# A change to a kernel

A Trainium2 kernel in Tile for eight cores. Each change is traced through the code before it is run; then its result is given, and at the end why.

## The inputs

From the reference program:

~~~python
kernel_name = 'mk_vit_tower_d1_tok_img768_r4_8f8e4e'
~~~

The reference program's inputs, by name, type and shape, before any split over the cores:

~~~text
x: bfloat16 [64, 3, 224, 224]
L0_tok_W: bfloat16 [192, 768]
L0_tok_b: bfloat16 [192]
L0_attn_qkv_w: bfloat16 [576, 192]
L0_attn_proj_w: bfloat16 [192, 192]
L0_attn_proj_b: bfloat16 [192]
L0_attn_rpe_w: bfloat16 [16, 8]
L0_ffn_w_fc_sh: bfloat16 [192, 192]
L0_ffn_w_proj_sh: bfloat16 [192, 192]
L0_ffn_w1: bfloat16 [8, 192, 192]
L0_ffn_w2: bfloat16 [8, 192, 192]
L0_ffn_router_w: bfloat16 [8, 192]
L0_ffn_balance_bias: bfloat16 [8]
~~~

## The kernel

This version passes the check below.

~~~python
from contextlib import ExitStack
import numpy as np
import ml_dtypes
import concourse.bass as bass
from concourse import bass_isa
import concourse.tile as tile
from concourse import mybir
BF = mybir.dt.bfloat16
F32 = mybir.dt.float32
ACT = mybir.ActivationFunctionType
ALU = mybir.AluOpType
AX = mybir.AxisListType
NPBF = ml_dtypes.bfloat16
def input_shard_spec():
    return {"x": (("core_a", "core_b", "hbm"), None, None, None)}
def _buckets():
    al, be, ga = 1.9, 3.8, 15.2
    hgt = 14
    co = np.stack(np.meshgrid(np.arange(hgt), np.arange(hgt), indexing="ij"), -1).reshape(-1, 2).astype(np.float64)
    d = np.round(np.sqrt(((co[:, None] - co[None]) ** 2).sum(-1)))
    li = np.minimum(np.round(al + np.log(np.maximum(d, 1e-9) / al) / np.log(ga / al) * (be - al)), be).astype(np.int64)
    b = np.where(d <= al, np.round(d).astype(np.int64), li)
    return b - b.min()
def _consts():
    bk = _buckets()
    assert bk.max() == 3
    perm = np.array([ph * 14 + pw for pw in range(14) for ph in range(14)])
    bk = bk[perm][:, perm]
    mask = np.zeros((126, 2, 196), np.float32)
    bc = np.zeros((126, 5, 196), np.float32)
    for m in range(3):
        for rm in range(3):
            for ph in range(14):
                p = m * 42 + rm * 14 + ph
                for pw in range(14):
                    if pw % 3 == rm:
                        mask[p, :, pw * 14 + ph] = 1.0
                for b in range(5):
                    pw = 3 * b + rm
                    if pw < 14:
                        bc[p, b] = bk[pw * 14 + ph] == m
    return mask.astype(NPBF), bc.astype(NPBF)
BLK = {0: [(0, 42), (42, 42), (84, 42), (126, 42), (168, 28)], 1: [None, None, (84, 42), (126, 42), (168, 28)]}
JT = [(0, 128), (128, 68)]
CH = [(0, 4), (4, 3)]
LIMIT = 128
def reserve(busy, t, d):
    k = 0
    while k < len(busy) and busy[k][0] < t + d:
        t = max(t, busy[k][1])
        k += 1
    while k > 0 and busy[k - 1][0] > t:
        k -= 1
    busy.insert(k, (t, t + d))
    del busy[:-40]
    return t
class Plan:
    def __init__(self):
        self.items = []
    def add(self, fn, pe=0.0, post=(), deps=(), prio=0, ring=None, mode="f", nr=1, rel=None):
        it = dict(fn=fn, pe=pe, post=post, deps=[d for d in deps if d is not None], prio=prio, ring=ring, mode=mode, nr=nr, rel=rel, done=None, n=len(self.items))
        self.items.append(it)
        return it
    def run(self, rings, filler=None):
        pe, eng = 0.0, {}
        slots = {k: [0.0] * n for k, n in rings.items()}
        mode = "f"
        left = list(self.items)
        while left:
            best = None
            for it in left:
                if any(d["done"] is None for d in it["deps"]):
                    continue
                st = max([pe] + [d["done"] for d in it["deps"]])
                if it["ring"]:
                    st = max(st, slots[it["ring"]][it["nr"] - 1])
                key = (st if st > pe + 60 else pe, it["prio"], it["n"])
                if best is None or key < best[0]:
                    best = (key, it, st)
            _, it, st = best
            left.remove(it)
            if filler and it["pe"]:
                d = 430 if pe < 5000 else 240
                while st - pe > d + 300:
                    filler()
                    pe += d
            it["fn"]()
            if it["pe"]:
                if filler and not it["ring"] and it["mode"] == "r":
                    filler = None
                if it["mode"] != mode:
                    st += 110
                    mode = it["mode"]
                pe = st + it["pe"]
                t = pe
            else:
                t = st
            free = None
            for k, (e, d) in enumerate(it["post"]):
                t = reserve(eng.setdefault(e, []), t + 130, d) + d
                if it["rel"] == k + 1:
                    free = t
            if free is None:
                free = t
            it["done"] = t + (130 if it["post"] else 0)
            if it["ring"]:
                sl = slots[it["ring"]]
                del sl[:it["nr"]]
                sl += [free + 60] * it["nr"]
        return pe
def kernel(tc, ins, outs):
    nc = tc.nc
    x = ins["x"]
    out = outs[0]
    maskN, bcN = _consts()
    maskD = nc.inline_tensor(maskN.reshape(126, 392), name="maskD")
    bcD = nc.inline_tensor(bcN.reshape(126, 980), name="bcD")
    idD = nc.inline_tensor(np.eye(128, dtype=np.float32).astype(NPBF), name="idD")
    with (
        tc.sbuf_pool(name="const", bufs=1) as cp,
        tc.sbuf_pool(name="big", bufs=1) as bp,
        tc.sbuf_pool(name="work", bufs=2) as wp,
        tc.psum_pool(name="ps_s", bufs=1) as ps_s,
        tc.psum_pool(name="ps_a", bufs=1) as ps_a,
        tc.psum_pool(name="ps_m", bufs=3) as ps_m,
        ExitStack() as ctx,
    ):
        ep_ctx = tc.sbuf_pool(name="early", bufs=1)
        ep = ep_ctx.__enter__()
        LP = {}
        warm = cp.tile([1, 1], F32, name="warm")
        nc.vector.memset(warm[:], 0.0)
        nc.scalar.activation(warm[:], warm[:], ACT.Exp)
        xt = ep.tile([120, 3, 16, 224], BF, name="xt")
        xv = x[:, :, :, :].rearrange("n c (ph py) w -> n ph c (py w)", py=16)
        def load_x_(ns):
            for n in ns:
                r0 = 64 * (n // 4) + 14 * (n % 4)
                nc.sync.dma_start(out=xt[r0:r0 + 14].rearrange("p c a b -> p c (a b)"), in_=xv[n])
        load_x_(range(4))
        ident = cp.tile([128, 128], BF, name="ident")
        nc.gpsimd.dma_start(out=ident[:], in_=idD[:, :])
        W = cp.tile([96, 2, 768], BF, name="W")
        nc.sync.dma_start(out=W[:], in_=ins["L0_tok_W"][:, :].rearrange("(a p) k -> p a k", p=96))
        tokb = cp.tile([128, 192], BF, name="tokb")
        nc.vector.memset(tokb[:], 0.0)
        nc.scalar.dma_start(out=tokb[0:1, :], in_=ins["L0_tok_b"][:].unsqueeze(0))
        one0 = cp.tile([128, 112], BF, name="one0")
        nc.vector.memset(one0[:], 0.0)
        nc.vector.memset(one0[0:1, :], 1.0)
        qkvw = cp.tile([96, 6, 192], BF, name="qkvw")
        nc.sync.dma_start(out=qkvw[:], in_=ins["L0_attn_qkv_w"][:, :].rearrange("(a p) k -> p a k", p=96))
        load_x_(range(4, 8))
        rpe = cp.tile([128, 8], BF, name="rpe")
        nc.vector.memset(rpe[:], 0.0)
        for r in range(4):
            nc.scalar.dma_start(out=rpe[32 * r:32 * r + 16, :], in_=ins["L0_attn_rpe_w"][:, :])
        maskS = cp.tile([126, 2, 196], BF, name="maskS")
        nc.sync.dma_start(out=maskS[:].rearrange("p a b -> p (a b)"), in_=maskD[:, :])
        bcS = cp.tile([126, 5, 196], BF, name="bcS")
        nc.sync.dma_start(out=bcS[:].rearrange("p a b -> p (a b)"), in_=bcD[:, :])
        pw_ = cp.tile([96, 2, 192], BF, name="pw_")
        nc.sync.dma_start(out=pw_[:], in_=ins["L0_attn_proj_w"][:, :].rearrange("(a p) k -> p a k", p=96))
        rw = cp.tile([8, 192], BF, name="rw")
        nc.sync.dma_start(out=rw[:], in_=ins["L0_ffn_router_w"][:, :])
        bb = cp.tile([112, 8], BF, name="bb")
        nc.sync.dma_start(out=bb[:], in_=ins["L0_ffn_balance_bias"][:].unsqueeze(0).to_broadcast([112, 8]))
        w1 = cp.tile([96, 2, 1536], BF, name="w1")
        w1v = ins["L0_ffn_w1"][:, :, :].rearrange("e (a p) h -> p a e h", a=2)
        for a in range(2):
            nc.sync.dma_start(out=w1[:, a].rearrange("p (e h) -> p e h", e=8), in_=w1v[:, a])
        w2 = cp.tile([128, 12, 192], BF, name="w2")
        nc.sync.dma_start(out=w2[:], in_=ins["L0_ffn_w2"][:, :, :].rearrange("e h c -> (e h) c").rearrange("(p k) c -> p k c", k=12))
        wf = cp.tile([96, 2, 192], BF, name="wf")
        nc.sync.dma_start(out=wf[:], in_=ins["L0_ffn_w_fc_sh"][:, :].rearrange("(a p) k -> p a k", a=2))
        wq = cp.tile([96, 2, 192], BF, name="wq")
        nc.sync.dma_start(out=wq[:], in_=ins["L0_ffn_w_proj_sh"][:, :].rearrange("(a p) k -> p a k", a=2))
        ones1 = cp.tile([128, 1], BF, name="ones1")
        nc.vector.memset(ones1[:], 1.0)
        mhalf = cp.tile([112, 1], F32, name="mhalf")
        nc.vector.memset(mhalf[:], -0.5)
        WT = cp.tile([128, 6, 192], BF, name="WT")
        wqk = cp.tile([96, 2, 2, 12, 32], BF, name="wqk")
        nc.vector.memset(wqk[:], 0.0)
        wv = cp.tile([96, 2, 192], BF, name="wv")
        wp_ = cp.tile([97, 2, 192], BF, name="wp_")
        rwT = cp.tile([96, 2, 8], BF, name="rwT")
        rr = cp.tile([128, 3, 42], BF, name="rr")
        nc.sync.dma_start(out=wp_[96:97, 1, :], in_=ins["L0_attn_proj_b"][:].unsqueeze(0))
        zero = cp.tile([128, 512], BF, name="zero")
        nc.vector.memset(zero[:], 0.0)
        wps = ps_s.tile([128, 512], F32, tag="s0", name="wps")
        def warm_pe():
            nc.tensor.matmul(wps[:], lhsT=zero[:, 0:128], rhs=zero[:], start=True, stop=True)
        pl = Plan()
        add = pl.add
        cpy = {"A": nc.scalar.copy, "V": nc.vector.tensor_copy, "G": nc.gpsimd.tensor_copy}
        def wt(k):
            def f():
                pt = ps_m.tile([128, 2, 96], BF, tag="mm", name="pt")
                for a in range(2):
                    nc.tensor.transpose(pt[:, a, :], W[:, a, k * 128:(k + 1) * 128], ident[0:96, 0:96])
                cpy["A" if k % 2 else "V"](WT[:, k, :], pt[:].rearrange("p a b -> p (a b)"))
            return f
        load_x = add(lambda: None, post=[("dma", 6800)])
        load_x2 = add(lambda: None, post=[("dma4", 12800)])
        load_q = add(lambda: None, post=[("dma2", 9300)])
        load_w = add(lambda: None, post=[("dma3", 8200)])
        WTi = [add(wt(k), pe=160, post=[("A" if k % 2 else "V", 260)], ring="mm", prio=-2, deps=[load_w]) for k in range(6)]
        def qkvprep(a):
            def f():
                pt = ps_m.tile([96, 2, 96], BF, tag="mm", name="pt2")
                for s in range(2):
                    nc.tensor.transpose(pt[:, s, :], qkvw[:, a, s * 96:(s + 1) * 96], ident[0:96, 0:96])
                if a < 4:
                  with tc.issue_after(H["last", "V"].ins):
                    dst = wqk[:, :, a // 2, (a % 2) * 6:(a % 2) * 6 + 6, 0:16]
                    src = pt[:].rearrange("p s (h d) -> p s h d", d=16)
                    if a < 2:
                        nc.vector.tensor_scalar_mul(dst, src, 0.25)
                    else:
                        nc.vector.tensor_copy(dst, src)
                else:
                    nc.scalar.copy(wv[:, :, (a - 4) * 96:(a - 3) * 96], pt[:])
            return f
        def rrprep():
            with tc.issue_after(H["last", "G"].ins):
                nc.gpsimd.tensor_tensor(
                    rr[:], rpe[:, 0:3].unsqueeze(2).to_broadcast([128, 3, 42]),
                    rpe[:, 3:4].unsqueeze(2).to_broadcast([128, 3, 42]), ALU.subtract,
                )
        def projprep(a):
            def f():
                pt = ps_m.tile([96, 2, 96], BF, tag="mm", name="pt3")
                for s in range(2):
                    nc.tensor.transpose(pt[:, s, :], pw_[:, a, s * 96:(s + 1) * 96], ident[0:96, 0:96])
                nc.vector.tensor_copy(wp_[0:96, :, a * 96:(a + 1) * 96], pt[:])
            return f
        def rwprep():
            pt = ps_m.tile([96, 2, 8], BF, tag="mm", name="pt4")
            for s in range(2):
                nc.tensor.transpose(pt[:, s, :], rw[:, s * 96:(s + 1) * 96], ident[0:8, 0:8])
            nc.vector.tensor_copy(rwT[:], pt[:])
        pT = [ep.tile([128, 6, 7, 2, 56], BF, name="pT%d" % f) for f in range(2)]
        xr = ep.tile([120, 3, 14, 16, 16], BF, name="xr")
        def ln(src, hn, stat_src=None):
            st = wp.tile([112, 6], F32, tag="st", name="st", bufs=4)
            mv = wp.tile([112, 2], F32, tag="mv", name="mv", bufs=4)
            rs = wp.tile([112, 1], F32, tag="rs", name="rs", bufs=4)
            nc.vector.bn_stats(st[:], src if stat_src is None else stat_src)
            nc.vector.bn_aggr(mv[:], st[:])
            nc.vector.tensor_scalar_add(mv[:, 1:2], mv[:, 1:2], 1e-5)
            nc.gpsimd.tensor_tensor(rs[:], mv[:, 1:2], mhalf[:], ALU.pow)
            nc.vector.tensor_scalar(hn[:], src, mv[:, 0:1], rs[:], op0=ALU.subtract, op1=ALU.mult)
        LNP = [("V", 270), ("V", 280), ("V", 180), ("G", 250), ("V", 270)]
        H = {}
        QKVW, RR = [], []
        def build_a(hf, prio):
            b0 = 64 * hf
            copies, PT = {}, []
            for c in range(3):
                for g in range(2):
                    e = "VAVGAV"[c * 2 + g] if hf == 0 else "GVGAGG"[c * 2 + g]
                    def cf(c=c, g=g, e=e):
                        src = xt[b0:b0 + 56, c, :, g * 112:g * 112 + 112].rearrange("p y (w q) -> p w y q", q=16)
                        H["last", e] = cpy[e](xr[b0:b0 + 56, c, 7 * g:7 * g + 7], src)
                    copies[c, g] = add(cf, post=[(e, {"V": 1000, "A": 1600, "G": 1650}[e])], deps=[load_x] if hf == 0 else [load_x2] if e == "G" else [load_x2, H[0]["embeds"][-1]], prio=prio - 3)
            for c in range(3):
                for g in range(2):
                    for u in range(2):
                        e = "A" if u == 0 else "V"
                        def tf(c=c, g=g, u=u, e=e):
                            pt = ps_m.tile([128, 7, 56], BF, tag="mm", name="ptp")
                            for w in range(7):
                                nc.tensor.transpose(
                                    pt[:, w, :],
                                    xr[b0:b0 + 56, c, g * 7 + w, u * 8:u * 8 + 8, :].rearrange("p a b -> p (a b)"),
                                    ident[b0:b0 + 56, b0:b0 + 56],
                                )
                            cpy[e](pT[hf][:, c * 2 + u, :, g, :], pt[:])
                        PT.append(add(tf, pe=330, post=[(e, 430)], deps=[copies[c, g], H[0]["first"] if hf else None], ring="mm", prio=prio, mode="x"))
            if hf == 0:
                QKVW[:] = [add(qkvprep(a), pe=120, post=[("V" if a < 4 else "A", 280)], ring="mm", prio=prio + 0.5, deps=[load_q] + PT) for a in range(6)]
                RR.append(add(rrprep, post=[("G", 300)], prio=prio + 0.5, deps=[load_q] + PT))
            h = bp.tile([112, 7, 192], F32, tag="h%d" % hf, name="h")
            hT = bp.tile([97, 2, 4, 14, 14], BF, tag="hT%d" % hf, name="hT")
            HT = []
            for t in range(7):
                box = {}
                def ef(t=t, box=box):
                    pm = ps_m.tile([112, 192], F32, tag="mm", name="pm")
                    for k in range(6):
                        nc.tensor.matmul(
                            pm[:], lhsT=pT[hf][:, k, t].rearrange("p g a -> p (g a)"), rhs=WT[:, k, :],
                            start=(k == 0), stop=False,
                        )
                    nc.tensor.matmul(pm[:], lhsT=one0[:], rhs=tokb[:], start=False, stop=True)
                    nc.scalar.copy(h[:, t, :], pm[:])
                    box["hn"] = wp.tile([112, 192], BF, tag="hn%d" % hf, name="hn", bufs=7)
                    ln(h[:, t, :], box["hn"], pm[:])
                em = add(ef, pe=650, post=LNP[1:], rel=1, deps=PT + WTi, ring="mm", prio=prio + 1)
                def hf_(t=t, box=box):
                    pt = ps_m.tile([96, 2, 112], BF, tag="mm", name="pth")
                    for s in range(2):
                        nc.tensor.transpose(pt[:, s, :], box["hn"][:, s * 96:(s + 1) * 96], ident[0:112, 0:112])
                    for half in range(2):
                        nc.scalar.copy(
                            hT[0:96, :, :, 7 * half + t, :],
                            pt[:, :, 56 * half:56 * half + 56].rearrange("p s (i a) -> p s i a", i=4),
                        )
                HT.append(add(hf_, pe=130, post=[("A", 150), ("A", 150)], deps=[em], ring="mm", prio=prio))
            hTf = hT[0:96].rearrange("p s i a b -> p s (i a b)")
            qT = bp.tile([128, 3, 784], BF, tag="qT%d" % hf, name="qT")
            kT = bp.tile([128, 3, 784], BF, tag="kT%d" % hf, name="kT")
            QKV = {}
            V = bp.tile([128, 4, 2, 12, 17], BF, tag="V%d" % hf, name="v")
            nc.gpsimd.memset(V[:, :, :, :, 16:17].rearrange("p a b h d -> p (a b h) d"), 1.0)
            for n in range(2):
                ns = slice(n * 392, n * 392 + 392)
                for m in range(3):
                    for qk, dst in ((0, qT), (1, kT)):
                        def qf(n=n, ns=ns, m=m, qk=qk, dst=dst):
                            pm = ps_m.tile([128, 392], F32, tag="mm", name="pmq")
                            for s in range(2):
                                nc.tensor.matmul(
                                    pm[:], lhsT=wqk[:, s, qk, 4 * m:4 * m + 4, :].rearrange("p a b -> p (a b)"),
                                    rhs=hTf[:, s, ns], start=(s == 0), stop=(s == 1),
                                )
                            cpy["A" if qk == 0 else "V"](dst[:, m, ns], pm[:])
                        QKV[n, m, qk] = add(qf, pe=400, post=[("A", 390) if qk == 0 else ("V", 480)], deps=HT + QKVW, ring="mm", prio=prio + (0 if n == 0 else 1.2))
                for i in (2 * n, 2 * n + 1):
                    for jt, (j0, jn) in enumerate(JT):
                        def vf(i=i, jt=jt, j0=j0, jn=jn):
                            pm = ps_m.tile([128, 192], F32, tag="mm", name="pmv")
                            js = slice(i * 196 + j0, i * 196 + j0 + jn)
                            for s in range(2):
                                nc.tensor.matmul(pm[0:jn], lhsT=hTf[:, s, js], rhs=wv[:, s, :], start=(s == 0), stop=(s == 1))
                            nc.scalar.copy(V[0:jn, i, jt, :, 0:16], pm[0:jn].rearrange("p (h d) -> p h d", d=16))
                        QKV[i, jt] = add(vf, pe=210, post=[("A", 220)], deps=HT + QKVW, ring="mm", prio=prio + (0.5 if n == 0 else 1.4))
            aN = bp.tile([128, 2, 4, 192], BF, tag="aN%d" % hf, name="aN")
            H[hf] = dict(h=h, qT=qT, kT=kT, V=V, aN=aN, QKV=QKV, embeds=HT, first=QKV[0, 1])
        def build_attn(hf, prio):
            qT, kT, V, aN, QKV = (H[hf][k] for k in ("qT", "kT", "V", "aN", "QKV"))
            units = []
            for pr in range(2):
                a, b = 2 * pr, 2 * pr + 1
                units += [[(a, 0), (a, 1)], [(b, 0), (b, 1)], [(a, 2), (b, 2)]]
            D = {}
            rzA = bp.tile([128, 2, 6, 2, 4], F32, tag="rz%d" % hf, name="rz")
            nc.gpsimd.memset(rzA[:], 1.0)
            def lrep(u, rs_):
                if u not in D:
                    D[u] = wp.tile([126, 4, 2, 196], BF, tag="D", name="D")
                for r in rs_:
                    pl_ = ps_m.tile([128, 2, 196], F32, tag="mm", name="pl")
                    for s, (i, m) in enumerate(units[u]):
                        nc.tensor.matmul(
                            pl_[0:126, s, :], lhsT=rr[32 * r:32 * r + 32].rearrange("p a b -> p (a b)"),
                            rhs=qT[32 * r:32 * r + 32, m, i * 196:i * 196 + 196], start=True, stop=True,
                        )
                    nc.vector.tensor_tensor(D[u][:, r], pl_[0:126], maskS[:], ALU.mult)
            def av_(u, P):
                av = ps_a.tile([128, 2, 2, 4, 17], F32, tag="av", name="av")
                for s, (i, m) in enumerate(units[u]):
                    for r in range(4):
                        hd = 4 * m + r
                        for it, (i0, n_) in enumerate(JT):
                            for jt, (j0, jn) in enumerate(JT):
                                nc.tensor.matmul(
                                    av[0:n_, it, s, r, :], lhsT=P[jt][0:jn, r, s, i0:i0 + n_],
                                    rhs=V[0:jn, i, jt, hd, :], start=(jt == 0), stop=(jt == 1),
                                )
                (i0_, m0), (i1_, m1) = units[u]
                for it, (_, n_) in enumerate(JT):
                    rz = rzA[:, it, u]
                    nc.vector.reciprocal(rz[0:n_], av[0:n_, it, :, :, 16])
                    if i0_ == i1_:
                        dst = aN[0:n_, it, i0_, 64 * m0:64 * m0 + 128].rearrange("p (s r d) -> p s r d", s=2, d=16)
                    else:
                        dst = aN[0:n_, it, i0_:i1_ + 1, 64 * m0:64 * m0 + 64].rearrange("p s (r d) -> p s r d", d=16)
                    nc.vector.tensor_tensor(
                        dst, av[0:n_, it, :, :, 0:16], rz[0:n_].unsqueeze(3).to_broadcast([n_, 2, 4, 16]), ALU.mult,
                    )
            def qk_(u, jt, S):
                j0, jn = JT[jt]
                for r in range(4):
                    S.append(ps_s.tile([128, 2, 196], F32, tag="s%d" % r, name="S"))
                for s, (i, m) in enumerate(units[u]):
                    for r in range(4):
                        nc.tensor.matmul(
                            S[r][0:jn, s, :], lhsT=kT[32 * r:32 * r + 32, m, i * 196 + j0:i * 196 + j0 + jn],
                            rhs=qT[32 * r:32 * r + 32, m, i * 196:i * 196 + 196],
                            start=(s == 0), stop=False, skip_group_check=True,
                        )
            def be_(u, jt, S, P):
                j0, jn = JT[jt]
                Pj = wp.tile([128, 4, 2, 196], BF, tag="P%d" % jt, name="P")
                blks = [(bi, bk) for bi, bk in enumerate(BLK[jt]) if bk]
                for r in range(4):
                    for bi, (b0, bn) in blks:
                        nc.tensor.matmul(
                            S[r][0:jn, :, b0:b0 + bn], lhsT=bcS[:, bi, j0:j0 + jn],
                            rhs=D[u][:, r, :, b0:b0 + bn], start=False, stop=(bi == 4), skip_group_check=True,
                        )
                    nc.scalar.activation(Pj[0:jn, r], S[r][0:jn], ACT.Exp)
                P[jt] = Pj
            def need(u, kinds):
                d = []
                for i, m in units[u]:
                    if "qk" in kinds:
                        d += [QKV[i // 2, m, 0], QKV[i // 2, m, 1]]
                    if "q" in kinds:
                        d += [QKV[i // 2, m, 0]]
                    if "v" in kinds:
                        d += [QKV[i, 0], QKV[i, 1]]
                return d
            nu = len(units)
            L = {}
            def add_l(u, rs_, deps, pr):
                L[u, rs_] = add(lambda: lrep(u, rs_), pe=230, post=[("V", 480), ("V", 480)], deps=deps + RR, ring="mm", nr=2, prio=pr, mode="r")
            AVI = list(H[0]["AVI"]) if hf else []
            npre = len(AVI)
            add_l(0, (0, 1), need(0, "q") + [H[0]["lastq"] if hf else None], prio)
            add_l(0, (2, 3), need(0, "q") + [L[0, (0, 1)]], prio)
            prev_be = H[0].get("be") if hf else None
            for u in range(nu):
                P = {}
                bes = []
                for jt in range(2):
                    S = []
                    q_ = add(lambda u=u, jt=jt, S=S: qk_(u, jt, S), pe=230, deps=need(u, ["qk"]) + [prev_be], prio=prio + u * 0.01, mode="r")
                    H[hf]["lastq"] = q_
                    if u + 1 < nu:
                        add_l(u + 1, (0, 1) if jt == 0 else (2, 3), need(u + 1, "q") + [q_], prio + u * 0.01)
                    nb = 5 if jt == 0 else 3
                    prev_be = add(
                        lambda u=u, jt=jt, S=S, P=P: be_(u, jt, S, P), pe=4 * nb * 43,
                        post=[("A", 380)] * 2 if jt == 0 else [("A", 380)] * 3, deps=[q_, L[u, (0, 1)], L[u, (2, 3)]] + (AVI[npre + u - 2:npre + u - 1] if npre + u >= 2 else []), prio=prio + u * 0.01,
                    )
                    bes.append(prev_be)
                AVI.append(add(lambda u=u, P=P: av_(u, P), pe=1000, post=[("V", 600)], deps=bes + need(u, "v") + AVI[-1:], prio=prio + u * 0.01 + 0.005))
            flag = {}
            def check():
                ok = wp.tile([128, 96], F32, tag="ok", name="ok", bufs=1)
                okp = wp.tile([128, 1], BF, tag="okp", name="okp", bufs=1)
                rzf = rzA[:].rearrange("p a b c d -> p (a b c d)")
                nc.vector.tensor_scalar(ok[:], rzf, 1e-25, None, op0=ALU.is_ge)
                nc.vector.scalar_tensor_tensor(ok[:], rzf, 1e15, ok[:], ALU.is_le, ALU.mult)
                nc.vector.tensor_reduce(okp[:], ok[:], AX.X, ALU.min)
                flag["p"] = okp
            def count():
                pc = ps_m.tile([128, 1], F32, tag="mm", name="pc")
                nc.tensor.matmul(pc[0:1, :], lhsT=flag["p"][:], rhs=ones1[:], start=True, stop=True)
                fl = bp.tile([1, 1], mybir.dt.int32, tag="fl%d" % hf, name="fl")
                nc.vector.tensor_copy(fl[:], pc[0:1, :])
                flag["t"] = fl
            def redo():
                v = nc.values_load(flag["t"][0:1, 0:1], min_val=0, max_val=128)
                with tc.If(v < LIMIT, preferred_fallthrough_block=False):
                    with tc.For_i(0, 4) as i:
                        with tc.For_i(0, 3) as m:
                            redo_one(i, m)
            def redo_one(i, m):
                Df = wp.tile([126, 4, 196], BF, tag="Df", name="Df", bufs=1)
                P = [wp.tile([128, 4, 196], BF, tag="Pf%d" % jt, name="Pf", bufs=1) for jt in range(2)]
                qf = wp.tile([128, 196], BF, tag="qf", name="qf", bufs=1)
                kf = wp.tile([128, 196], BF, tag="kf", name="kf", bufs=1)
                nc.vector.tensor_copy(qf[:], qT[:].rearrange("p m i -> p (m i)")[:, bass.ds(m * 784 + i * 196, 196)])
                nc.vector.tensor_copy(kf[:], kT[:].rearrange("p m i -> p (m i)")[:, bass.ds(m * 784 + i * 196, 196)])
                for r in range(4):
                    pl_ = ps_m.tile([128, 196], F32, tag="mm", name="plf")
                    nc.tensor.matmul(
                        pl_[0:126], lhsT=rr[32 * r:32 * r + 32].rearrange("p a b -> p (a b)"),
                        rhs=qf[32 * r:32 * r + 32, :], start=True, stop=True,
                    )
                    nc.vector.tensor_tensor(Df[:, r], pl_[0:126], maskS[:, 0], ALU.mult)
                for r in range(4):
                    T = [wp.tile([128, 196], F32, tag="T%d" % jt, name="T", bufs=1) for jt in range(2)]
                    M = wp.tile([128, 196], F32, tag="M", name="M", bufs=1)
                    nc.vector.memset(T[1][:], -3.0e38)
                    for jt, (j0, jn) in enumerate(JT):
                        S = ps_m.tile([128, 196], F32, tag="mm", name="Sf")
                        nc.tensor.matmul(
                            S[0:jn], lhsT=kf[32 * r:32 * r + 32, j0:j0 + jn],
                            rhs=qf[32 * r:32 * r + 32, :],
                            start=True, stop=False, skip_group_check=True,
                        )
                        for bi, bk in enumerate(BLK[jt]):
                            if bk:
                                nc.tensor.matmul(
                                    S[0:jn, bk[0]:bk[0] + bk[1]], lhsT=bcS[:, bi, j0:j0 + jn],
                                    rhs=Df[:, r, bk[0]:bk[0] + bk[1]], start=False, stop=(bi == 4), skip_group_check=True,
                                )
                        nc.vector.tensor_copy(T[jt][0:jn], S[0:jn])
                    nc.vector.tensor_tensor(M[:], T[0][:], T[1][:], ALU.max)
                    nc.gpsimd.partition_all_reduce(M[:], M[:], 128, bass_isa.ReduceOp.max)
                    for jt, (j0, jn) in enumerate(JT):
                        nc.vector.tensor_tensor(T[jt][0:jn], T[jt][0:jn], M[0:jn], ALU.subtract)
                        nc.scalar.activation(P[jt][0:jn, r], T[jt][0:jn], ACT.Exp)
                av = ps_m.tile([128, 2, 4, 17], F32, tag="mm", name="avf")
                rz = wp.tile([128, 2, 4], F32, tag="rzf", name="rzf", bufs=1)
                for r in range(4):
                    for it, (i0, n_) in enumerate(JT):
                        for jt, (j0, jn) in enumerate(JT):
                            nc.tensor.matmul(
                                av[0:n_, it, r, :], lhsT=P[jt][0:jn, r, i0:i0 + n_],
                                rhs=V[0:jn].rearrange("p i j h d -> p (i j h d)")[:, bass.ds(i * 408 + m * 68 + (jt * 204 + r * 17), 17)],
                                start=(jt == 0), stop=(jt == 1),
                            )
                for it, (_, n_) in enumerate(JT):
                    nc.vector.reciprocal(rz[0:n_, it], av[0:n_, it, :, 16])
                    nc.vector.tensor_tensor(
                        aN[0:n_, it].rearrange("p i c -> p (i c)")[:, bass.ds(i * 192 + m * 64, 64)].rearrange("p (r d) -> p r d", d=16),
                        av[0:n_, it, :, 0:16], rz[0:n_, it].unsqueeze(2).to_broadcast([n_, 4, 16]), ALU.mult,
                    )
            CK = add(check, post=[("V", 120), ("V", 170), ("V", 170), ("x%d" % hf, 500)], deps=AVI[npre:], prio=prio + 1)
            CN = add(count, pe=30, post=[("V", 100), ("x%d" % hf, 900)], deps=[CK], ring="mm", rel=1, prio=prio + 1)
            H[hf]["AV"] = [add(redo, pe=400, deps=[CN], prio=prio + 1.5)]
            AVI.extend([H[hf]["AV"][0]])
            H[hf]["be"] = prev_be
            H[hf]["AVI"] = AVI[:-1]
        def build_moe(hf, prio, mprio, gate):
            h, aN, AVI = H[hf]["h"], H[hf]["aN"], H[hf]["AV"]
            st_ = {}
            def begin():
                st_["aT"] = bp.tile([97, 2, 7, 2, 4, 14], BF, tag="hT%d" % hf, name="aT")
                nc.gpsimd.memset(st_["aT"][96:97, 1], 1.0)
                st_["h2"] = bp.tile([112, 7, 192], F32, tag="h2%d" % hf, name="h2")
                st_["xT"] = bp.tile([96, 2, 784], BF, tag="xT%d" % hf, name="xT")
            B = add(begin, deps=gate, prio=prio - 1)
            AT = []
            for i in range(4):
                def af(i=i):
                    pt = ps_m.tile([96, 2, 196], BF, tag="mm", name="pta")
                    for it, (i0, n_) in enumerate(JT):
                        for s in range(2):
                            nc.tensor.transpose(pt[:, s, i0:i0 + n_], aN[0:n_, it, i, s * 96:(s + 1) * 96], ident[0:n_, 0:n_])
                    for s in range(2):
                        (nc.scalar.copy if s == 0 else nc.vector.tensor_copy)(
                            st_["aT"][0:96, s, :, :, i, :].rearrange("p t g a -> p g t a"),
                            pt[:, s].rearrange("p (g t a) -> p g t a", g=2, t=7),
                        )
                AT.append(add(af, pe=260, post=[("V", 270)], deps=[B, AVI[0]], ring="mm", prio=prio))
            XT = []
            for t in range(7):
                box = {}
                def pf(t=t, box=box):
                    aT, h2 = st_["aT"], st_["h2"]
                    pm = ps_m.tile([112, 192], F32, tag="mm", name="pmp")
                    nc.tensor.matmul(pm[:], lhsT=aT[0:96, 0, t].rearrange("p g i a -> p (g i a)"), rhs=wp_[0:96, 0, :], start=True, stop=False)
                    nc.tensor.matmul(pm[:], lhsT=aT[:, 1, t].rearrange("p g i a -> p (g i a)"), rhs=wp_[:, 1, :], start=False, stop=True)
                    nc.vector.tensor_tensor(h2[:, t, :], pm[:], h[:, t, :], ALU.add)
                    box["xn"] = wp.tile([112, 192], BF, tag="hn%d" % hf, name="xn", bufs=7)
                    ln(h2[:, t, :], box["xn"])
                pi = add(pf, pe=230, post=LNP, rel=1, deps=AT + PW, ring="mm", prio=prio)
                def xf(t=t, box=box):
                    pt = ps_m.tile([96, 2, 112], BF, tag="mm", name="ptx")
                    for s in range(2):
                        nc.tensor.transpose(pt[:, s, :], box["xn"][:, s * 96:(s + 1) * 96], ident[0:112, 0:112])
                    nc.scalar.copy(st_["xT"][:, :, t * 112:(t + 1) * 112], pt[:])
                XT.append(add(xf, pe=130, post=[("A", 240)], deps=[pi], ring="mm", prio=prio))
            def rt(name, shape=(112, 7, 8), dt=F32):
                return wp.tile(list(shape), dt, tag="rt" + name, name=name)
            def bc8(t_):
                return t_.to_broadcast([112, 7, 8])
            def router():
                xT = st_["xT"]
                lg = ps_m.tile([112, 7, 8], F32, tag="mm", name="lg")
                for t in range(7):
                    for s in range(2):
                        nc.tensor.matmul(lg[:, t, :], lhsT=xT[:, s, t * 112:(t + 1) * 112], rhs=rwT[:, s, :], start=(s == 0), stop=(s == 1))
                sc = rt("sc")
                nc.scalar.activation(sc[:], lg[:], ACT.Exp, scale=-1.0)
                nc.vector.tensor_scalar_add(sc[:], sc[:], 1.0)
                nc.vector.reciprocal(sc[:], sc[:])
                sel = rt("sel")
                nc.vector.tensor_tensor(sel[:], sc[:], bb[:].unsqueeze(1).to_broadcast([112, 7, 8]), ALU.add)
                top = rt("top")
                for t in range(7):
                    nc.vector.max(top[:, t, :], sel[:, t, :])
                nc.vector.memset(top[:, :, 2:8], 3.0e38)
                rest = rt("rest")
                for t in range(7):
                    nc.vector.match_replace(rest[:, t, :], top[:, t, :], sel[:, t, :], -3.0e38)
                comb = rt("comb")
                nc.vector.tensor_tensor(comb[:], rest[:], sel[:], ALU.not_equal)
                nc.vector.tensor_tensor(comb[:], comb[:], sc[:], ALU.mult)
                tw = rt("tw", (112, 7, 1))
                nc.vector.tensor_reduce(tw[:], comb[:], AX.X, ALU.add)
                nc.vector.tensor_scalar_add(tw[:], tw[:], 1e-20)
                nc.vector.reciprocal(tw[:], tw[:])
                cw = rt("cw")
                nc.vector.tensor_tensor(cw[:], comb[:], bc8(tw[:]), ALU.mult)
                ce = wp.tile([112, 56, 16], BF, tag="ce", name="ce", bufs=2)
                nc.gpsimd.tensor_copy(ce[:], cw[:].rearrange("p t e -> p (t e)").unsqueeze(2).to_broadcast([112, 56, 16]))
                st_["ce"] = ce
            R = add(router, pe=500, post=[("A", 150), ("V", 3600), ("G", 900)], rel=1, deps=XT + PW, ring="mm", prio=prio)
            def cbt():
                cev = st_["ce"][:].rearrange("p (t e) r -> p t (e r)", t=7)
                st_["cb"] = LP["lp"].tile([128, 784], BF, tag="cb", name="cb", bufs=2)
                pt = ps_m.tile([128, 7, 112], BF, tag="mm", name="ptc")
                for t in range(7):
                    nc.tensor.transpose(pt[:, t, :], cev[:, t, :], ident[0:112, 0:112])
                nc.scalar.copy(st_["cb"][:], pt[:].rearrange("p a b -> p (a b)"))
            CB = add(cbt, pe=430, post=[("A", 720)], deps=[R, SWAP], ring="mm", prio=prio)
            for ci, (g0, gn) in enumerate(CH):
                w = gn * 112
                ns = slice(g0 * 112, g0 * 112 + w)
                pr = mprio + ci * 0.1
                cst = {}
                def mb(cst=cst, ci=ci):
                    cst["hS"] = LP["lp"].tile([128, 14, 448], BF, tag="hS%d" % ci, name="hS")
                    cst["yo"] = bp.tile([112, 4, 192], BF, tag="yo%d%d" % (hf, ci), name="yo")
                MB = add(mb, deps=XT[g0:g0 + gn] + [SWAP] + LP.get("UP", []) + LP.get(("DN", ci), []), prio=pr)
                groups = [(12, 13)] + [(2 * k, 2 * k + 1) for k in range(6)]
                UP, SC = [], []
                for gi, grp in enumerate(groups):
                    mm_ = 96 if gi == 0 else 128
                    prs = []
                    for j, slot in enumerate(grp):
                        def uf(j=j, slot=slot, gi=gi, mm_=mm_, w=w, ns=ns, cst=cst):
                            xT = st_["xT"]
                            pm = ps_m.tile([128, 448], F32, tag="mm", name="pmu")
                            for s in range(2):
                                lhsT = wf[:, s, j * 96:(j + 1) * 96] if gi == 0 else w1[:, s, slot::12]
                                nc.tensor.matmul(pm[0:mm_, 0:w], lhsT=lhsT, rhs=xT[:, s, ns], start=(s == 0), stop=(s == 1))
                            nc.scalar.activation(cst["hS"][0:mm_, slot, 0:w], pm[0:mm_, 0:w], ACT.Relu)
                        prs.append(add(uf, pe=w + 20, post=[("A", w * 0.84 + 60)], deps=[MB], ring="mm", prio=pr))
                    se = "G" if gi in (0, 3, 5) else "V"
                    def qf2(grp=grp, mm_=mm_, w=w, cst=cst, se=se):
                        hv = cst["hS"][0:mm_, grp[0]:grp[1] + 1, 0:w]
                        (nc.gpsimd if se == "G" else nc.vector).tensor_tensor(hv, hv, hv, ALU.mult)
                    UP.append(add(qf2, post=[(se, w * (3.3 if se == "G" else 1.06) + 60)], deps=prs, prio=pr))
                    if gi:
                        def cf2(grp=grp, w=w, ns=ns, cst=cst):
                            hv = cst["hS"][:, grp[0]:grp[1] + 1, 0:w]
                            nc.vector.tensor_tensor(hv, hv, st_["cb"][:, ns].unsqueeze(1).to_broadcast([128, 2, w]), ALU.mult)
                        SC.append(add(cf2, post=[("V", w * 1.06 + 60)], deps=[UP[-1], CB], prio=pr))
                LP["UP"] = UP
                DN = []
                for t in range(g0, g0 + gn):
                    def df(t=t, g0=g0, cst=cst):
                        hS = cst["hS"]
                        ts = slice((t - g0) * 112, (t - g0 + 1) * 112)
                        pm = ps_m.tile([112, 192], F32, tag="mm", name="pmy")
                        for j in range(2):
                            nc.tensor.matmul(pm[:], lhsT=hS[0:96, 12 + j, ts], rhs=wq[:, j, :], start=(j == 0), stop=False)
                        for k in range(12):
                            nc.tensor.matmul(pm[:], lhsT=hS[:, k, ts], rhs=w2[:, k, :], start=False, stop=(k == 11))
                        nc.vector.tensor_tensor(cst["yo"][:, t - g0, :], pm[:], st_["h2"][:, t, :], ALU.add)
                    DN.append(add(df, pe=1400, post=[("V", 270)], deps=UP + SC, ring="mm", prio=pr + 0.05))
                def sf(g0=g0, gn=gn, cst=cst, ci=ci):
                    ev = LP["lp"].tile([112, 8, gn * 192], BF, tag="ev%d" % ci, name="ev")
                    yf = cst["yo"][:, 0:gn].rearrange("p t c -> p (t c)")
                    with tc.collective(replica_groups=[list(range(8))], shared_outs=[ev[:]], sems=1) as cc:
                        (recv,) = cc.sems
                        cc.remote_dma_broadcast_einops(ev[:], yf, remote_sem=recv, repeat="R p f -> S p R f")
                        cc.wait_inc(recv, 16, acquire=[ev[:]])
                    ov = out[:, :, :].rearrange("(r f i) (a g t) c -> f g (i a) r (t c)", r=8, f=2, a=14, g=2)
                    for half in range(2):
                        eng = nc.sync
                        eng.dma_start(out=ov[hf, half, :, :, g0 * 192:(g0 + gn) * 192], in_=ev[56 * half:56 * half + 56])
                LP["DN", ci] = DN
                LP["SF", ci] = [add(sf, deps=DN + LP.get(("SF", ci), []), prio=mprio - 50)]
        build_a(0, 0)
        build_a(1, 20)
        build_attn(0, 10)
        PW = [add(projprep(a), pe=120, post=[("V", 280)], ring="mm", prio=25, deps=H[1]["embeds"]) for a in range(2)]
        PW.append(add(rwprep, pe=80, post=[("V", 100)], ring="mm", prio=25, deps=H[1]["embeds"]))
        def swap():
            ep_ctx.__exit__(None, None, None)
            LP["lp"] = ctx.enter_context(tc.sbuf_pool(name="late", bufs=1, reuse_waits="tile"))
        SWAP = add(swap, deps=H[1]["embeds"], prio=-100)
        build_attn(1, 30)
        build_moe(0, 40, 50, H[0]["AV"])
        build_moe(1, 35, 60, H[1]["AV"])
        with tc.manual_schedule(engines={mybir.EngineType.PE}):
            est = pl.run({"mm": 3}, warm_pe)
            print("EST", est)
~~~

## The check

Each version is built for the chip and then run in the instruction-level simulator with its race detector on. The run must end, and the outputs must be finite and agree with the reference within bounds. A version can fail by a data race, a semaphore race, a deadlock, NaN or inf, wrong values, a read of memory that it has not written, or a refusal by the build. The simulator fills memory that was never written with NaN and refuses most reads of bytes that still belong to an earlier tile. Tile gives a tile its slot at its first write; tiles of one tag take their slots in the order in which the code first writes them, while other ready work may be reordered; a deadlock over slots is found when the kernel is built.

## Change 1, to the kernel above

~~~diff
--- before.py
+++ after.py
@@ -43,6 +43,7 @@
 BLK = {0: [(0, 42), (42, 42), (84, 42), (126, 42), (168, 28)], 1: [None, None, (84, 42), (126, 42), (168, 28)]}
 JT = [(0, 128), (128, 68)]
 CH = [(0, 4), (4, 3)]
+SEND = [(0, 4), (4, 2), (6, 1)]
 LIMIT = 128
 def reserve(busy, t, d):
     k = 0
@@ -649,19 +650,21 @@
                             nc.tensor.matmul(pm[:], lhsT=hS[:, k, ts], rhs=w2[:, k, :], start=False, stop=(k == 11))
                         nc.vector.tensor_tensor(cst["yo"][:, t - g0, :], pm[:], st_["h2"][:, t, :], ALU.add)
                     DN.append(add(df, pe=1400, post=[("V", 270)], deps=UP + SC, ring="mm", prio=pr + 0.05))
-                def sf(g0=g0, gn=gn, cst=cst, ci=ci):
-                    ev = LP["lp"].tile([112, 8, gn * 192], BF, tag="ev%d" % ci, name="ev")
-                    yf = cst["yo"][:, 0:gn].rearrange("p t c -> p (t c)")
-                    with tc.collective(replica_groups=[list(range(8))], shared_outs=[ev[:]], sems=1) as cc:
-                        (recv,) = cc.sems
-                        cc.remote_dma_broadcast_einops(ev[:], yf, remote_sem=recv, repeat="R p f -> S p R f")
-                        cc.wait_inc(recv, 16, acquire=[ev[:]])
-                    ov = out[:, :, :].rearrange("(r f i) (a g t) c -> f g (i a) r (t c)", r=8, f=2, a=14, g=2)
-                    for half in range(2):
-                        eng = nc.sync
-                        eng.dma_start(out=ov[hf, half, :, :, g0 * 192:(g0 + gn) * 192], in_=ev[56 * half:56 * half + 56])
                 LP["DN", ci] = DN
-                LP["SF", ci] = [add(sf, deps=DN + LP.get(("SF", ci), []), prio=mprio - 50)]
+                for si, (p0, pn) in enumerate(SEND):
+                    if not g0 <= p0 < g0 + gn:
+                        continue
+                    def sf(p0=p0, pn=pn, g0=g0, cst=cst, si=si):
+                        cc, evs = LP["cc"]
+                        ev = evs[hf, si]
+                        k = hf * len(SEND) + si
+                        yf = cst["yo"][:, p0 - g0:p0 - g0 + pn].rearrange("p t c -> p (t c)")
+                        cc.remote_dma_broadcast_einops(ev[:], yf, remote_sem=cc.sems[k], repeat="R p f -> S p R f")
+                        cc.wait_inc(cc.sems[k], 16, acquire=[ev[:]])
+                        ov = out[:, :, :].rearrange("(r f i) (a g t) c -> f g (i a) r (t c)", r=8, f=2, a=14, g=2)
+                        for half in range(2):
+                            nc.sync.dma_start(out=ov[hf, half, :, :, p0 * 192:(p0 + pn) * 192], in_=ev[56 * half:56 * half + 56])
+                    LP["SF"] = [add(sf, deps=[OPEN] + DN[p0 - g0:p0 - g0 + pn] + LP.get("SF", []), prio=mprio - 50)]
         build_a(0, 0)
         build_a(1, 20)
         build_attn(0, 10)
@@ -672,6 +675,16 @@
             LP["lp"] = ctx.enter_context(tc.sbuf_pool(name="late", bufs=1, reuse_waits="tile"))
         SWAP = add(swap, deps=H[1]["embeds"], prio=-100)
         build_attn(1, 30)
+        def open_cc():
+            evs = {
+                (f, si): LP["lp"].tile([112, 8, pn * 192], BF, tag="ev%d%d" % (f, si), name="ev")
+                for f in range(2) for si, (_, pn) in enumerate(SEND)
+            }
+            cc = ctx.enter_context(
+                tc.collective(replica_groups=[list(range(8))], shared_outs=[e[:] for e in evs.values()], sems=2 * len(SEND))
+            )
+            LP["cc"] = cc, evs
+        OPEN = add(open_cc, deps=[SWAP, H[1]["AV"][0]], prio=-100)
         build_moe(0, 40, 50, H[0]["AV"])
         build_moe(1, 35, 60, H[1]["AV"])
         with tc.manual_schedule(engines={mybir.EngineType.PE}):
~~~

### Trace

1. The diff, in order.
 - `SEND = [(0, 4), (4, 2), (6, 1)]` is a new constant that cuts the seven token tiles into three sends.
 - `sf` is rewritten. Its per-send `ev` tile and `tc.collective` go. It now takes `cc, evs` from `LP["cc"]`, uses semaphore `k`, sends a slice of `yo`, waits for 16 and stores to `out`.
 - The `LP["SF", ci]` chains become one `LP["SF"]` chain, with `OPEN` and only the matching `DN` items as dependencies.
 - `open_cc` is new. It makes six `ev%d%d` tiles in the late pool and opens one collective with six semaphores, held by `ctx`. `OPEN` depends on `SWAP` and `H[1]["AV"][0]`.

2. Are the slices and shapes right? For `ci=0`, `g0=0, gn=4`, and only `(0,4)` passes the test `g0 <= p0 < g0 + gn`. It sends `yo[:, 0:4]`, 768 columns, to `ev` `[112, 8, 768]`. For `ci=1`, `g0=4, gn=3`, so `(4,2)` sends `yo[:, 0:2]` (384 columns) and `(6,1)` sends `yo[:, 2:3]` (192 columns). The output columns are 0:768, 768:1152 and 1152:1344. Together they cover 7*192 = 1344 exactly once. Shapes and coverage close.

3. Are the bytes of `yo` written before each send? `df` writes `cst["yo"][:, t - g0, :]`. The dependencies are `DN[0:4]`, `DN[0:2]` and `DN[2:3]`, which are the writers of those slices. `cst` is bound as a default argument, and `mb` fills it before `UP`, hence before `DN`. The tags `yo00`, `yo01`, `yo10`, `yo11` are never shared between halves. This closes on the dependency list, with Tile's own tracking for the data.

4. Can a wait be met by another send's increments? `k = hf * len(SEND) + si` gives 0, 1, 2 for half 0 and 3, 4, 5 for half 1. `sems=2 * len(SEND)` is 6. Each semaphore has one send and one wait of 16, the count each old collective waited for after one broadcast. No semaphore is reused, so the early-fill hazard of two transfers sharing one semaphore, described in the Trainium skill's DMA page, does not arise here.

5. Could a peer write an `ev` before that core has released the early tiles? `open_cc` names all six outputs in `shared_outs`, and it comes after `SWAP`. The opening of the collective must cover the reuse of their bytes, as each old opening did for `ev0` and `ev1`. Every `ev` now has its own tag, so no second send overwrites a buffer whose store is still reading. `acquire=[ev[:]]` precedes both output DMAs. The internals of the opening are not printed. On the printed lines no conflict appears.

6. Does the open collective enclose a conditional? Redo 1 is `H[1]["AV"][0]`, and `OPEN` waits for it. Redo 0 has no direct edge to `OPEN`. Its priority is 11.5 and it follows the first attention, while redo 1 follows six more units at priority 30, so the greedy plan emits redo 0 first. `OPEN` costs no PE time and has priority -100, so it is taken once ready. `sf` depends on `OPEN`, so `LP["cc"]` exists. At exit `ctx` closes the collective first and the late pool second.

7. Does the send chain cycle? The order is hf0 si0, si1, si2, then hf1 si0, si1, si2. No `MB`, `UP` or `DN` item depends on `SF`. Every core traces the same plan, so peers send in the same order. No cycle.

8. Space. One `ev` takes 8*pn*192*2 = 3072*pn bytes per partition. Before: 12288 + 9216 = 21504, shared by both halves. After: 2*(12288 + 6144 + 3072) = 43008. Late pool: `cb` 2*1568 = 3136, `hS0` and `hS1` 25088, `ev` 43008, total 71232. The early pool was 21504 + 18816 + 21504 = 61824, so the late pool now sets the peak.

9. The other pools, with tiles padded to 32 bytes.
 - `const`: the large ones are `w1` 6144, `w2` 4608, `W` 3072, `wqk` 3072, `qkvw` 2304, `WT` 2304, `bcS` 1984, `zero` 1024 (24512). The five 768-byte tiles `pw_`, `wf`, `wq`, `wv`, `wp_` give 3840. `maskS` 800, `tokb` 384, `rw` 384, `ident` 256, `rr` 256, `one0` 224 and six of 32 give 2496. Sum 30848.
 - `big`: `h` 10752, `hT` 6272, `qT` 9408, `kT` 9408, `V` 6528, `aN` 6144, `rz` 768, `fl` 64, `h2` 10752, `xT` 6272, `yo` 6144. Sum 72512.
 - `work`: statistics 384, `hn` 5376, `D` 6272, `P` 12544, `ok` and `okp` 416, `Df` 1568, `Pf` 3136, `qf` and `kf` 832, `T` 1600, `M` 800, `rzf` 32, six `rt` tags 2688, `tw` 64, `ce` 3584. Sum 39296.
 The three make 142656.

10. The peak before was 142656 + 61824 = 204480. After it is 142656 + 71232 = 213888. The Trainium skill's SBUF page gives 224 KiB less a 16 KiB descriptor scratch, about 208 KiB, which is 212992 bytes. The new peak is 896 bytes over. Without padding, only about 600 bytes come off, which still leaves it over. The `ident` load is issued from gpsimd, so the scratch is in use. Could a tag be counted twice? `aT` shares `hT`, `xn` shares `hn`, and each was counted once. `const`, `big` and `work` stay open while `late` is open, so nothing else overlaps.

11. Weighing. Slices, semaphores, ordering and lifetimes close. The one finding is the late pool, doubled in its `ev` part, which carries the SBUF total slightly past the usable size. It would be met at allocation, on every schedule. The margin is small and the limit is stated as approximate, so doubt remains. The forecast is a refusal by the build for lack of space.

Verdict before the run: the build refuses it (chance of passing: 32 in 100).

### Result

The version was refused by the build.

~~~text
ValueError: Not enough space for pool "late" with 69.5625 kb per partition, max_allocated=0 in MemoryType.SB. There was 68.53125 kb per partition left
Pool allocated at kernel.py:770
~~~

## Trying a fix

Steps 8 to 10 of the trace found this fault. The message's 69.5625 kb for pool "late" is step 8's 71232 bytes, set off by six separate `ev%d%d` tiles. The 68.53125 kb left is 70176 bytes, so the shortage is 1056 bytes, against step 10's 896. `W` is dead before `SWAP`, yet occupies 3072 bytes of `const`.

~~~diff
--- before.py
+++ after.py
@@ -142,5 +142,5 @@
         ident = cp.tile([128, 128], BF, name="ident")
         nc.gpsimd.dma_start(out=ident[:], in_=idD[:, :])
-        W = cp.tile([96, 2, 768], BF, name="W")
+        W = ep.tile([96, 2, 768], BF, name="W")
         nc.sync.dma_start(out=W[:], in_=ins["L0_tok_W"][:, :].rearrange("(a p) k -> p a k", p=96))
         tokb = cp.tile([128, 192], BF, name="tokb")
~~~

Moving `W` leaves 73248 bytes for the 71232 of `late`, 2016 spare. The early peak is unchanged, with 64896 bytes in that pool. Every `wt` precedes the embeds and thus `SWAP`, and Tile tracks reuse of the bytes of `W`. All six receive buffers and semaphores stay. The remaining risk is a second fault in the long-lived collective, opened inside the manual schedule and closed outside it, which the refusal could have hidden. Chance of passing: 70 in 100.

The patched version passed the check.

The run confirms that the moved `W` brings the version within the space; the patched version was not run on a chip. The patch cures the fault: `W` now lies in the early pool, which is closed at `SWAP`, after the last read of `W` and before the late pool opens, so its bytes come back for `late`. It gives up no part of the change; late tiles may now have to wait for readers of `W`. `qkvw`, 2304 bytes and also last read before `SWAP`, could move likewise.

## Why change 1 failed

The rule that decides is that the pool which replaces another must fit together with every pool still open. It comes from the build's own accounting: `const`, `big` and `work` stay open around `late`, and only the early pool's bytes come back. Before the change `ev0` and `ev1` served both halves, so `late` took 49728 bytes, less than the early pool's 61824, and the early pool set the peak.

On a chip. The build refuses this version, so no program exists and nothing reaches a chip.

The trace in hindsight. The forecast was right, and steps 8 to 10 decided it.

One number in step 10 is off: "The new peak is 896 bytes over". The build's own figures give 1056. The recount of `const`, `big` and `work` gives the trace's 142656 again. The missing 160 bytes belong to something the printed lines do not show, or to a limit slightly below 212992.

The result settles the doubt whether the total fits, but not the exact limit. Step 5 rested on internals of the collective's opening that are not printed, and step 6 on the greedy order. The patched version keeps both places unchanged; its pass in the simulator showed no fault there.

To carry over. When a change adds tags, buffers or larger tiles to a pool, add up that pool in bytes together with every pool open at the same time, and compare the sum with about 208 KiB per partition, since one KiB can decide. A pool that replaces another gets back only the bytes of the pool that was closed.
